# A change to a kernel

A Trainium2 kernel in raw Bass. Each change is traced through the code before it is run; then its result is given, and at the end why.

## The inputs

From the reference program:

~~~python
kernel_name = 'mk_flamingo_gated_d1_seqx_r2_82c4ff'
~~~

The reference program's inputs, by name, type and shape:

~~~text
x: float32 [2, 2048, 512]
ctx_1024: float32 [2, 128, 512]
mask_BxSxS2_bk0: bool [2, 2048, 128]
g_xattn: float32 [1]
g_ffn: float32 [1]
L0_xattn_Wq: float32 [512, 512]
L0_xattn_Wkv: float32 [512, 1024]
L0_xattn_Wproj: float32 [512, 512]
L0_xattn_bproj: float32 [512]
L0_ffn_W: float32 [32, 512, 512]
L0_ffn_b: float32 [32, 512]
L0_ffn_ids: int32 [8]
L0_ffn_weights: float32 [8]
~~~

## The kernel

This version passes the check below. Parts that the changes do not touch are left out, as marked.

~~~python
from contextlib import ExitStack
import numpy as np
import concourse.bass as bass
from concourse import mybir
def flamingo_program(nc, x, ctx_in, mask, g_attn, g_ffn, wq, wkv, wproj, bproj, ffn_w, ffn_b, ids,
                     weights, eye, out):
    F32, F32R, BF16, U8 = mybir.dt.float32, mybir.dt.float32r, mybir.dt.bfloat16, mybir.dt.uint8
    ALU, ACT = mybir.AluOpType, mybir.ActivationFunctionType
    P = 128
    B, N, C = x.shape
    M = ctx_in.shape[1]
    H = 16
    D = C // H
    SCALE = float(D) ** -0.5
    MASKED = -1e38
    EPS = 1e-5
    KB = C // P
    HG = P // D
    T = 4
    TOK = T * P
    CHUNKS = B * N // TOK
    UNITS = KB * T
    KROWS = 3 * D
    NK = ids.shape[0]
    REP = 16 * 3 * HG
    assert M == P and HG == 4 and KB == 4 and B == 2 and CHUNKS % 2 == 0
    x_v = x.rearrange("b (c t p) d -> b c p t d", t=T, p=P)
    out_v = out.rearrange("b (c t p) d -> b c p t d", t=T, p=P)
    mask_v = mask.rearrange("b (c t p) m -> b c p t m", t=T, p=P)
    ffn_v = ffn_w.rearrange("a (t p) d -> a p t d", p=P)
    ctx = ExitStack()
    with ctx:
        def sb(name, shape, dt, where=ctx):
            return where.enter_context(nc.sbuf_tensor(name, shape, dt))
        def sem(name):
            return ctx.enter_context(nc.semaphore(name))
        with ExitStack() as early:
            wq_raw = sb("wq_raw", [P, KB, C], F32, early)
        q_stack = sb("q_stack", [P, H, TOK], F32R)
        with ExitStack() as early:
            wkv_raw = sb("wkv_raw", [P, KB, 2 * C], F32, early)
# ... lines 42 to 52 left out
        with ExitStack() as early:
            ctx_sb = sb("ctx_sb", [P, B, C], F32, early)
            ctx_t = sb("ctx_t", [P, KB, B * M], F32, early)
            wp_raw = sb("wp_raw", [P, KB, C], F32, early)
        xres = [sb(f"xres{i}", [P, T, C], F32) for i in range(2)]
        xn_hi = sb("xn_hi", [P, KB, TOK], F32R)
        xn_lo = sb("xn_lo", [P, KB, TOK], F32R)
        xin = sb("xin", [P, T, C], F32)
        x1n = [sb(f"x1n{i}", [P, C], F32) for i in range(2)]
        wq_hi = sb("wq_hi", [P, KB, C], F32R)
        wq_lo = sb("wq_lo", [P, KB, C], F32R)
        wp_hi = sb("wp_hi", [P, KB, C], F32R)
        wp_lo = sb("wp_lo", [P, KB, C], F32R)
        wf_hi = sb("wf_hi", [P, KB, C], F32R)
        wf_lo = sb("wf_lo", [P, KB, C], F32R)
        k_stack = sb("k_stack", [P, B, H, M], F32R)
        v_sb = sb("v_sb", [P, B, C], F32)
        bias_p = sb("bias_p", [P, C], F32)
        bias_f = sb("bias_f", [P, C], F32)
        with ExitStack() as early:
            k_hi = sb("k_hi", [P, B * KB, M], F32R, early)
            k_lo = sb("k_lo", [P, B * KB, M], F32R, early)
        probs = [sb(f"probs{i}", [P, HG, M + 1], F32) for i in range(4)]
        b_raw = [sb(f"b_raw{i}", [P, C], F32) for i in range(2)]
        q_hi = [sb(f"q_hi{i}", [P, TOK], F32R) for i in range(2)]
        q_lo = [sb(f"q_lo{i}", [P, TOK], F32R) for i in range(2)]
        scores = [sb(f"scores{i}", [P, HG, M + 1], F32) for i in range(2)]
        probs_t = [sb(f"probs_t{i}", [P, HG, P], F32) for i in range(2)]
        neg_max = sb("neg_max", [P, 4, HG], F32)
# ... lines 82 to 101 left out
        bank = [ctx.enter_context(nc.psum_tensor(f"bank{i}", [P, TOK], F32)) for i in range(8)]
        S_BANK, PT_BANK, O_BANK = (0, 1), (2, 3), 4
        PROJ_BANK, Q_BANK, FFN_BANK = 5, 6, 7
        XT_BANKS = (6, 7, 6, 7)
        WF_BANKS = (5, 7, 5, 7)
        s_ident, s_gates, s_ctx = sem("ident_in"), sem("gates_in"), sem("ctx_in")
        s_wkv, s_wq, s_wp = sem("wkv_in"), sem("wq_in"), sem("wp_in")
        s_w, s_wmix = [sem("w_in0"), sem("w_in1")], sem("w_mixed")
        x_in, mask_in = sem("x_in"), sem("mask_in")
        res_in = [sem("res_in0"), sem("res_in1")]
        setup_v, setup_p = sem("setup_v"), sem("setup_p")
        s_tanh, s_ctxt_mm, s_ctxt = sem("tanh_ready"), sem("ctx_t_mm"), sem("ctx_t_ready")
        s_k_mm, s_v_mm, s_v = sem("k_mm"), sem("v_mm"), sem("v_ready")
        s_khi, s_klo, s_kst = sem("k_hi_ready"), sem("k_lo_ready"), sem("k_stack_in")
        s_wqs, s_wph, s_wpl = sem("wq_split"), sem("wp_hi_ready"), sem("wp_lo_ready")
        s_wft_mm, s_wf = sem("wf_t_mm"), sem("wf_hi_ready")
        stat1, rstd1, xn_ready = sem("stat1"), sem("rstd1"), sem("xn_ready")
        xt_mm, xt_hi, xt_lo = sem("xt_mm"), sem("xt_hi"), sem("xt_lo")
        q_mm, qh_ready, ql_ready = sem("q_mm"), sem("qh_ready"), sem("ql_ready")
        q_in = [sem(f"q_in{g}") for g in range(KB)]
        mask_ready = sem("mask_ready")
        st_mm, st_read, exp_ready = sem("st_mm"), sem("st_read"), sem("exp_ready")
# ... lines 124 to 126 left out
        res_ready = sem("res_ready")
        pj_mm, x1_ready, stat2 = sem("pj_mm"), sem("x1_ready"), sem("stat2")
        rstd2, h_ready, x1b_ready = sem("rstd2"), sem("h_ready"), sem("x1b_ready")
        ht_mm, ht_hi, ht_lo = sem("ht_mm"), sem("ht_hi"), sem("ht_lo")
        ff_mm, ffn_bank_read = sem("ff_mm"), sem("ffn_bank_read")
        stored = sem("stored")
        passed = sem("passed")
        block = ctx.enter_context(nc.Block())
        def wait_apart(engine, signal, value):
            engine.wait_ge(signal, value)
            engine.sem_inc(passed)
        def in_steps(engine, step):
            loops = (CHUNKS - 4) // 2
            step(0, 0, before=False)
            with engine.Fori(0, loops) as i:
                step(i, 1)
                step(i, 2)
            step(loops, 1)
            step(loops, 2, ahead=False)
            step(loops + 1, 1, after=False, ahead=False)
            step(loops + 1, 2, units=False, after=False, ahead=False)
        def in_range(j, before, units, after):
            return before if j < 0 else units if j < UNITS else after
        def chunk_of(view, i, k):
            c = i + k // 2
            if isinstance(c, int):
                return view[k % 2, c]
            return view[k % 2, bass.ds(c, 1)].rearrange("o p t d -> (o p) t d")
        @block.sync
        def _(sp):
            def load_x(i, k):
                sp.dma_start(xin[:], chunk_of(x_v, i, k)).then_inc(x_in, 16)
            def load_mask(i, k):
                sp.dma_start(mask_u8[:], chunk_of(mask_v, i, k)).then_inc(mask_in, 16)
            def load_res(i, k):
                sp.dma_start(xres[k % 2][:], chunk_of(x_v, i, k)).then_inc(res_in[k % 2], 16)
            def copy_q(c, g):
                wait_apart(sp, qh_ready, 4 * c + g + 1)
                wait_apart(sp, ql_ready, 4 * c + g + 1)
                for block_no, part in enumerate((q_hi, q_lo, q_hi)):
                    for h in range(HG):
                        sp.dma_start(q_stack[D * block_no:D * block_no + D, HG * g + h, :].bitcast(F32),
                                     part[g % 2][D * h:D * h + D, :].bitcast(F32)).then_inc(q_in[g], 16)
            def load_adapter(k):
                a = sp.value_load(ids[k:k + 1].unsqueeze(0), min_val=0, max_val=ffn_w.shape[0] - 1)
                if k >= 2:
                    sp.wait_ge(s_wmix, 2 * (k - 1))
                sp.dma_start(w_raw[k % 2][:], ffn_v[bass.ds(a, 1)].rearrange(
                    "o p t d -> (o p) t d")).then_inc(s_w[k % 2], 16)
                sp.dma_start(b_raw[k % 2][:], ffn_b[bass.ds(a, 1), :].rearrange(
                    "o d -> (o d)").partition_broadcast(P)).then_inc(s_w[k % 2], 16)
            sp.dma_start(ident_sb[:], eye[:, :]).then_inc(s_ident, 16)
            sp.dma_start(ctx_sb[:], ctx_in.rearrange("b p d -> p b d")).then_inc(s_ctx, 16)
            load_x(0, 0)
            sp.dma_start(wkv_raw[:], wkv.rearrange("(k p) n -> p k n", p=P)).then_inc(s_wkv, 16)
            sp.dma_start(wq_raw[:], wq.rearrange("(k p) n -> p k n", p=P)).then_inc(s_wq, 16)
            load_mask(0, 0)
            sp.dma_start(gates[:, 0:1], g_attn.partition_broadcast(P)).then_inc(s_gates, 16)
            sp.dma_start(gates[:, 1:2], g_ffn.partition_broadcast(P)).then_inc(s_gates, 16)
            sp.dma_start(mix[:], weights.partition_broadcast(P)).then_inc(s_gates, 16)
            sp.dma_start(bias_p[:], bproj.partition_broadcast(P)).then_inc(s_gates, 16)
            sp.dma_start(wp_raw[:], wproj.rearrange("(k p) n -> p k n", p=P)).then_inc(s_wp, 16)
            sp.wait_ge(mask_ready, 1)
            load_mask(0, 1)
            sp.wait_ge(s_khi, KB)
            sp.wait_ge(s_klo, KB)
            stack = k_stack[:].bitcast(F32).rearrange("p b (g h) m -> p (b g) h m", h=HG)
            for block_no, part in enumerate((k_hi, k_hi, k_lo)):
                for h in range(HG):
                    sp.dma_start(stack[D * block_no:D * block_no + D, :, h, :],
                                 part[D * h:D * h + D, :, :].bitcast(F32)).then_inc(s_kst, 16)
            sp.wait_ge(xt_mm, 4)
            load_x(0, 1)
            load_adapter(0)
            sp.wait_ge(s_wqs, 2)
            for g in range(KB):
                copy_q(0, g)
# ... lines 204 to 208 left out
            load_adapter(2)
            def step(i, k, before=True, units=True, after=True, ahead=True):
                s = 2 * i + k
                for g in range(KB):
                    if g == 0 and ahead:
                        wait_apart(sp, xt_mm, 4 * s + 8)
                        load_x(i, k + 2)
                    if not before and g < 3:
                        load_adapter(3 + 2 * g)
                        if g < 2:
                            load_adapter(4 + 2 * g)
                    if after:
                        wait_apart(sp, st_mm, UNITS * s + T * g + T)
                        copy_q(s + 1, g)
                    if g == 2 and ahead:
                        wait_apart(sp, mask_ready, s + 2)
                        load_mask(i, k + 2)
                    if before:
                        for t in ((), (0,), (1,), (2, 3))[g]:
                            wait_apart(sp, ffn_bank_read, 4 * s + t + 1)
                            sp.dma_start(chunk_of(out_v, i, k - 1)[:, t, :],
                                         xres[(k - 1) % 2][:, t, :]).then_inc(stored, 16)
                if before and after:
                    wait_apart(sp, stored, 64 * s)
                    load_res(i, k + 1)
# ... lines 234 to 236 left out
        def _(pool):
            def convert_mask(c, k):
                wait_apart(pool, mask_in, 16 * c + 16)
                nc.gpsimd.tensor_scalar(mask_bf[k % 2][:], mask_u8[:], MASKED, None,
                                        ALU.mult).then_inc(mask_ready, 1)
            def rstd_x(c):
                pool.wait_ge(stat1, 6 * c + 6)
                nc.gpsimd.tensor_tensor(rs1[:], ve1[:], m_half[:], ALU.pow).then_inc(rstd1, 1)
            def norm_x(c, t):
                wait_apart(pool, rstd1, c + 1)
                nc.gpsimd.tensor_scalar(xin[:, t, :], xin[:, t, :], nm1[:, t:t + 1],
                                        rs1[:, t:t + 1], ALU.add, ALU.mult).then_inc(xn_ready, 1)
            def divide(s, j):
                pool.wait_ge(inv_ready, UNITS * s + j + 1)
                nc.gpsimd.tensor_tensor(probs[j % 4][:, :, 0:M], probs[j % 4][:, :, 0:M],
                                        z_inv[:, j % 4, :].unsqueeze(2).to_broadcast([P, HG, M]),
                                        ALU.mult).then_inc(norm_ready, 1)
# ... lines 254 to 262 left out
            divide(0, 0)
            def step(i, k, before=True, units=True, after=True, ahead=True):
                s = 2 * i + k
                def add_bias(t):
                    pool.wait_ge(res_in[k % 2], 16 * (i + k // 2) + 16)
                    if not before:
                        pool.wait_ge(setup_v, 2)
                    nc.gpsimd.tensor_tensor(xres[k % 2][:, t, :], xres[k % 2][:, t, :], bias_p[:],
                                            ALU.add).then_inc(res_ready, 1)
                for g in range(KB):
                    for p in range(T):
                        j = T * g + p
                        if in_range(j + 1, before, units, after):
                            divide(s, j + 1)
                        if p == 0 and units and g >= 1:
                            add_bias(g - 1)
                        if (g, p) == (1, 2) and after:
                            if before:
                                pool.wait_ge(st_read, UNITS * s)
                            convert_mask(s + 1, k + 1)
                        if p == 2 and before:
                            f, xr = 4 * s - 4 + g, xres[(k - 1) % 2][:, g, :]
                            pool.wait_ge(stat2, 3 * f + 3)
                            nc.gpsimd.tensor_tensor(rs2[:, g:g + 1], ve2[:, g:g + 1], m_half[:, g:g + 1],
                                                    ALU.pow).then_inc(rstd2, 1)
                            wait_apart(pool, rstd2, f + 1)
                            nc.gpsimd.tensor_scalar(x1n[g % 2][:], xr, nm2[:, g:g + 1],
                                                    rs2[:, g:g + 1], ALU.add, ALU.mult).then_inc(h_ready, 1)
                        if p == 3 and before:
                            pool.wait_ge(h_ready, f + 1)
                            nc.gpsimd.tensor_tensor(xr, xr, bias_f[:], ALU.add).then_inc(x1b_ready, 1)
                        if g == 3 and ahead:
                            if p == 0:
                                rstd_x(s + 2)
                            norm_x(s + 2, p)
                if units:
                    add_bias(T - 1)
                if not before:
                    pool.wait_ge(s_wmix, 2 * NK)
            in_steps(pool, step)
        @block.scalar
        def _(act):
            def xt_high(c, banks):
                for t in range(T):
                    act.wait_ge(xt_mm, 4 * c + t + 1)
                    nc.scalar.copy(xn_hi[:, :, t * P:t * P + P],
                                   bank[banks[t]][:].rearrange("p (k n) -> p k n", k=KB)).then_inc(xt_hi, 1)
            def q_high(c, g, src):
                act.wait_ge(q_mm, 4 * c + g + 1)
                if g >= 2:
                    act.wait_ge(q_in[g - 2], REP * c + REP)
                elif not (isinstance(c, int) and c == 0):
                    act.wait_ge(q_in[g + 2], REP * c)
                nc.scalar.copy(q_hi[g % 2][:], bank[src][:]).then_inc(qh_ready, 1)
            def exponentials(s, j, first):
                act.wait_ge(st_read, UNITS * s + j + 1)
                if not (first and j < 4):
                    act.wait_ge(pt_mm, UNITS * s + j - 3)
                for h in range(HG):
                    last = nc.scalar.activation(probs[j % 4][:, h, :], scores[j % 2][:, h, :], ACT.Exp,
                                                bias=neg_max[:, j % 4, h:h + 1], scale=-1.0,
                                                accum_out=z_sum[:, j % 4, h:h + 1])
                last.then_inc(exp_ready, 1)
            act.wait_ge(s_gates, 64)
            nc.scalar.activation(tanh_g[:], gates[:], ACT.Tanh).then_inc(s_tanh, 1)
            for b in range(B):
                act.wait_ge(s_ctxt_mm, b + 1)
                nc.scalar.copy(ctx_t[:, :, b * M:b * M + M],
                               bank[4 + b][:].rearrange("p (k n) -> p k n", k=KB)).then_inc(s_ctxt, 1)
            xt_high(0, range(T))
            act.wait_ge(s_wq, 16)
            nc.scalar.copy(wq_hi[:], wq_raw[:]).then_inc(s_wqs, 1)
            for g in range(KB):
                act.wait_ge(s_k_mm, g + 1)
                nc.scalar.copy(k_hi[:].rearrange("p (b g) m -> p g b m", b=B)[:, g],
                               bank[g][:, 0:B * M].rearrange("p (b m) -> p b m", b=B)).then_inc(s_khi, 1)
            for g in range(KB):
                q_high(0, g, g)
            for b in range(B):
                act.wait_ge(s_v_mm, b + 1)
                nc.scalar.copy(v_sb[:, b, :], bank[6 + b][:]).then_inc(s_v, 1)
            act.wait_ge(setup_v, 3)
            nc.scalar.copy(wp_hi[:], wp_raw[:]).then_inc(s_wph, 1)
            exponentials(0, 0, True)
            exponentials(0, 1, True)
            def step(i, k, before=True, units=True, after=True, ahead=True):
                s = 2 * i + k
                def move_probs(j):
                    act.wait_ge(pt_mm, UNITS * s + j + 1)
                    if before or j >= 2:
                        act.wait_ge(u_mm, UNITS * s + j - 1)
                    nc.scalar.copy(probs_t[j % 2][:].rearrange("p h n -> p (h n)"),
                                   bank[PT_BANK[j % 2]][:]).then_inc(pt_ready, 1)
                def o_high(g):
                    act.wait_ge(u_mm, UNITS * s + T * g + T)
                    nc.scalar.copy(o_hi[(k + g // KB) % 2][:, g % KB, :], bank[O_BANK][:]).then_inc(oh_ready, 1)
                for g in range(KB):
                    for p in range(T):
                        j = T * g + p
                        if in_range(j + 2, before, units, after):
                            exponentials(s, j + 2, not before)
                        if units:
                            move_probs(j)
                        if p == 0 and in_range(j - 1, before, units, after):
                            o_high(g - 1)
                        if j == 0 and after:
                            xt_high(s + 1, XT_BANKS)
                        if p == 3:
                            if before:
                                act.wait_ge(ht_mm, 4 * s - 4 + g + 1)
                                nc.scalar.copy(h_hi[g % 2][:], bank[FFN_BANK][:].rearrange(
                                    "p (k n) -> p k n", k=KB)).then_inc(ht_hi, 1)
                            if after:
                                q_high(s + 1, g, Q_BANK)
                if not before:
                    for o in range(KB):
                        act.wait_ge(s_wft_mm, o + 1)
                        nc.scalar.copy(wf_hi[:, o, :], bank[WF_BANKS[o]][:]).then_inc(s_wf, 1)
            in_steps(act, step)
        @block.vector
        def _(dve):
            def stats_x(c, t):
                dve.wait_ge(x_in, 16 * c + 16)
                nc.vector.bn_stats(bn1[:, t, :], xin[:, t, :]).then_inc(stat1, 1)
                if t == T - 1:
                    wait_apart(dve, stat1, 6 * c + 4)
                    for u in range(T):
                        last = nc.vector.bn_aggr(mv1[:, u, :], bn1[:, u, :])
                    last.then_inc(stat1, 1)
                    dve.wait_ge(stat1, 6 * c + 5)
                    nc.vector.tensor_scalar(nm1[:], mv1[:, :, 0], -1.0, None, ALU.mult)
                    nc.vector.tensor_scalar(ve1[:], mv1[:, :, 1], EPS, None, ALU.add).then_inc(stat1, 1)
            def xt_low(c, banks):
                for t in range(T):
                    dve.wait_ge(xt_hi, 4 * c + t + 1)
                    part = slice(t * P, t * P + P)
                    nc.vector.tensor_tensor(xn_lo[:, :, part], bank[banks[t]][:].rearrange("p (k n) -> p k n", k=KB),
                                            xn_hi[:, :, part].bitcast(F32), ALU.subtract).then_inc(xt_lo, 1)
            def q_low(c, g, src):
                dve.wait_ge(qh_ready, 4 * c + g + 1)
                nc.vector.tensor_tensor(q_lo[g % 2][:], bank[src][:], q_hi[g % 2][:].bitcast(F32),
                                        ALU.subtract).then_inc(ql_ready, 1)
            def mask_scores(s, k, j, first):
                c = j // UNITS
                wait_apart(dve, mask_ready, s + c + 1)
                wait_apart(dve, st_mm, UNITS * s + j + 1)
                if not (first and j < 2):
                    wait_apart(dve, exp_ready, UNITS * s + j - 1)
                for h in range(HG):
                    last = nc.vector.tensor_tensor_reduce(
                        out=scores[j % 2][:, h, 0:M], in0=bank[S_BANK[j % 2]][:, h * M:h * M + M],
                        in1=mask_bf[(k + c) % 2][:, j % T, :], scale=-SCALE, scalar=0.0,
                        op0=ALU.add, op1=ALU.min, accum_out=neg_max[:, j % 4, h:h + 1])
                last.then_inc(st_read, 1)
            def invert(s, j):
                dve.wait_ge(exp_ready, UNITS * s + j + 1)
                nc.vector.reciprocal(z_inv[:, j % 4, :], z_sum[:, j % 4, :]).then_inc(inv_ready, 1)
            def mix_adapter(k):
                dve.wait_ge(s_w[k % 2], 32 * (k // 2) + 32)
                if k == 0:
                    dve.wait_ge(setup_v, 1)
                    nc.vector.tensor_scalar(w_acc[:], w_raw[0][:], mix[:, 0:1], None, ALU.mult).then_inc(s_wmix, 1)
                    nc.vector.tensor_scalar(bias_f[:], b_raw[0][:], mix[:, 0:1], None, ALU.mult).then_inc(s_wmix, 1)
                    return
                dve.wait_ge(s_wmix, 2 * k)
                flat = lambda a: a[:].rearrange("p k n -> p (k n)")
                nc.vector.scalar_tensor_tensor(out=flat(w_acc), in0=flat(w_raw[k % 2]), scalar=mix[:, k:k + 1],
                                               in1=flat(w_acc), op0=ALU.mult, op1=ALU.add).then_inc(s_wmix, 1)
                nc.vector.scalar_tensor_tensor(out=bias_f[:], in0=b_raw[k % 2][:], scalar=mix[:, k:k + 1],
                                               in1=bias_f[:], op0=ALU.mult, op1=ALU.add).then_inc(s_wmix, 1)
            for i in range(2):
                nc.vector.memset(scores[i][:, :, M:M + 1], 0.0)
            for t in range(T):
                stats_x(0, t)
            dve.wait_ge(s_tanh, 1)
            nc.vector.tensor_scalar(mix[:], mix[:], tanh_g[:, 1:2], None, ALU.mult).then_inc(setup_v, 1)
            nc.vector.tensor_scalar(bias_p[:], bias_p[:], tanh_g[:, 0:1], None, ALU.mult).then_inc(setup_v, 1)
            xt_low(0, range(T))
            dve.wait_ge(s_wqs, 1)
            nc.vector.tensor_tensor(wq_lo[:], wq_raw[:], wq_hi[:].bitcast(F32), ALU.subtract).then_inc(s_wqs, 1)
            for g in range(KB):
                dve.wait_ge(s_khi, g + 1)
                nc.vector.tensor_tensor(k_lo[:].rearrange("p (b g) m -> p g b m", b=B)[:, g],
                                        bank[g][:, 0:B * M].rearrange("p (b m) -> p b m", b=B),
                                        k_hi[:].bitcast(F32).rearrange("p (b g) m -> p g b m", b=B)[:, g],
                                        ALU.subtract).then_inc(s_klo, 1)
            q_low(0, 0, 0)
            q_low(0, 1, 1)
            dve.wait_ge(s_wp, 16)
            nc.vector.tensor_scalar(wp_raw[:], wp_raw[:], tanh_g[:, 0:1], None, ALU.mult).then_inc(setup_v, 1)
            q_low(0, 2, 2)
            q_low(0, 3, 3)
# ... lines 455 to 460 left out
            invert(0, 0)
            dve.wait_ge(s_wph, 1)
            nc.vector.tensor_tensor(wp_lo[:], wp_raw[:], wp_hi[:].bitcast(F32), ALU.subtract).then_inc(s_wpl, 1)
            invert(0, 1)
            def step(i, k, before=True, units=True, after=True, ahead=True):
                s = 2 * i + k
                def o_low(g):
                    dve.wait_ge(oh_ready, KB * s + g + 1)
                    at = (k + g // KB) % 2
                    nc.vector.tensor_tensor(o_lo[at][:, g % KB, :], bank[O_BANK][:],
                                            o_hi[at][:, g % KB, :].bitcast(F32),
                                            ALU.subtract).then_inc(ol_ready, 1)
                def add_output(t):
                    xr = xres[(k - 1) % 2][:, t, :]
                    dve.wait_ge(ff_mm, 4 * s - 3 + t)
                    dve.wait_ge(x1b_ready, 4 * s - 3 + t)
                    nc.vector.tensor_tensor(xr, bank[FFN_BANK][:], xr, ALU.add).then_inc(ffn_bank_read, 1)
                for g in range(KB):
                    f, xr = 4 * s - 4 + g, xres[(k - 1) % 2][:, g, :]
                    for p in range(T):
                        j = T * g + p
                        if in_range(j + 3, before, units, after):
                            mask_scores(s, k, j + 3, not before)
                        if p == 0 and in_range(j - 1, before, units, after):
                            o_low(g - 1)
                        if j == 0 and after:
                            xt_low(s + 1, XT_BANKS)
                        if p == 1 and before:
                            dve.wait_ge(pj_mm, f + 1)
                            dve.wait_ge(res_ready, f + 1)
                            nc.vector.tensor_tensor(xr, bank[PROJ_BANK][:], xr, ALU.add).then_inc(x1_ready, 1)
                            dve.wait_ge(x1_ready, f + 1)
                            nc.vector.bn_stats(bn2[:, g, :], xr).then_inc(stat2, 1)
                            wait_apart(dve, stat2, 3 * f + 1)
                            nc.vector.bn_aggr(mv2[:, g, :], bn2[:, g, :]).then_inc(stat2, 1)
                            dve.wait_ge(stat2, 3 * f + 2)
                            nc.vector.tensor_scalar(nm2[:, g:g + 1], mv2[:, g, 0:1], -1.0, None, ALU.mult)
                            nc.vector.tensor_scalar(ve2[:, g:g + 1], mv2[:, g, 1:2], EPS, None,
                                                    ALU.add).then_inc(stat2, 1)
                        if g == 2 and ahead:
                            stats_x(s + 2, p)
                        if not before and p % 2 == 1 and 1 + 2 * g + p // 2 < NK:
                            mix_adapter(1 + 2 * g + p // 2)
                        if in_range(j + 2, before, units, after):
                            invert(s, j + 2)
                        if p == 2 and before and g >= 1:
                            add_output(g - 1)
                        if p == 3 and before:
                            dve.wait_ge(ht_hi, f + 1)
                            nc.vector.tensor_tensor(h_lo[g % 2][:], bank[FFN_BANK][:].rearrange(
                                "p (k n) -> p k n", k=KB), h_hi[g % 2][:].bitcast(F32),
                                ALU.subtract).then_inc(ht_lo, 1)
                        if p == 3 and after:
                            q_low(s + 1, g, Q_BANK)
                if before:
                    add_output(T - 1)
                if not before:
                    for o in range(KB):
                        dve.wait_ge(s_wf, o + 1)
                        nc.vector.tensor_tensor(wf_lo[:, o, :], bank[WF_BANKS[o]][:], wf_hi[:, o, :].bitcast(F32),
                                                ALU.subtract).then_inc(ffn_bank_read, 1)
            in_steps(dve, step)
        @block.tensor
        def _(pe):
            mm = nc.tensor.matmul
            def split_product(dst, lhs_h, lhs_l, rhs_h, rhs_l, blocks=range(KB)):
                for k in blocks:
                    mm(dst, lhs_h(k), rhs_h(k), start=(k == 0), stop=False)
                    mm(dst, lhs_h(k), rhs_l(k), start=False, stop=False)
                    last = mm(dst, lhs_l(k), rhs_h(k), start=False, stop=(k == KB - 1))
                return last
            def transpose_x(c, t, dst):
                pe.wait_ge(xn_ready, 4 * c + t + 1)
                for k in range(KB):
                    last = nc.tensor.transpose(bank[dst][:, k * P:k * P + P], xin[:, t, k * P:k * P + P], ident)
                last.then_inc(xt_mm, 1)
            def queries(g, dst, blocks=range(KB)):
                cols = slice(g * P, g * P + P)
                return split_product(bank[dst][:], lambda k: wq_hi[:, k, cols], lambda k: wq_lo[:, k, cols],
                                     lambda k: xn_hi[:, k, :], lambda k: xn_lo[:, k, :], blocks)
            def unit_scores(s, k, j, first):
                c, g, t = j // UNITS, j % UNITS // T, j % T
                if t == 0:
                    pe.wait_ge(q_in[g], REP * (s + c) + REP)
                if not (first and j < 2):
                    pe.wait_ge(st_read, UNITS * s + j - 1)
                for h in range(HG):
                    last = mm(bank[S_BANK[j % 2]][:, h * M:h * M + M],
                              q_stack[0:KROWS, HG * g + h, t * P:t * P + P],
                              k_stack[0:KROWS, (k + c) % 2, HG * g + h, :], start=True, stop=True)
                last.then_inc(st_mm, 1)
            pe.wait_ge(s_ident, 16)
            pe.wait_ge(s_ctx, 16)
            for b in range(B):
                for k in range(KB):
                    last = nc.tensor.transpose(bank[4 + b][:, k * P:k * P + P], ctx_sb[:, b, k * P:k * P + P], ident)
                last.then_inc(s_ctxt_mm, 1)
            for t in range(T):
                transpose_x(0, t, t)
            pe.wait_ge(s_wkv, 16)
            pe.wait_ge(s_ctxt, B)
            for g in range(KB):
                pe.wait_ge(xt_lo, g + 1)
                for k in range(KB):
                    last = mm(bank[g][:, 0:B * M], wkv_raw[:, k, g * P:g * P + P], ctx_t[:, k, :],
                              start=(k == 0), stop=(k == KB - 1))
                last.then_inc(s_k_mm, 1)
            pe.wait_ge(s_wqs, 2)
            for g in range(KB):
                pe.wait_ge(s_klo, g + 1)
                queries(g, g).then_inc(q_mm, 1)
            for b in range(B):
                for k in range(KB):
                    last = mm(bank[6 + b][:], ctx_t[:, k, b * M:b * M + M], wkv_raw[:, k, C:2 * C],
                              start=(k == 0), stop=(k == KB - 1))
                last.then_inc(s_v_mm, 1)
            pe.wait_ge(s_kst, 16 * 3 * HG)
            pe.wait_ge(ql_ready, 2)
            for j in range(3):
                unit_scores(0, 0, j, True)
            pe.wait_ge(ql_ready, 4)
            pe.wait_ge(s_v, B)
            def step(i, k, before=True, units=True, after=True, ahead=True):
                s = 2 * i + k
                def transpose_probs(j):
                    pe.wait_ge(norm_ready, UNITS * s + j + 1)
                    if before or j >= 2:
                        pe.wait_ge(pt_ready, UNITS * s + j - 1)
                    for h in range(HG):
                        last = nc.tensor.transpose(bank[PT_BANK[j % 2]][:, h * P:h * P + P],
                                                   probs[j % 4][:, h, 0:M], ident)
                    last.then_inc(pt_mm, 1)
                def products(j):
                    c, g, t = j // UNITS, j % UNITS // T, j % T
                    pe.wait_ge(pt_ready, UNITS * s + j + 1)
                    if t == 0 and (before or j > 0):
                        pe.wait_ge(ol_ready, KB * s + j // T)
                    for h in range(HG):
                        at = D * (HG * g + h)
                        last = mm(bank[O_BANK][D * h:D * h + D, t * P:t * P + P],
                                  v_sb[:, (k + c) % 2, at:at + D], probs_t[j % 2][:, h, :],
                                  start=True, stop=True, skip_group_check=True)
                    last.then_inc(u_mm, 1)
                def project(t, blocks):
                    part, at = slice(t * P, t * P + P), (k - 1) % 2
                    return split_product(bank[PROJ_BANK][:], lambda q: o_hi[at][:, q, part],
                                         lambda q: o_lo[at][:, q, part], lambda q: wp_hi[:, q, :],
                                         lambda q: wp_lo[:, q, :], blocks)
                def adapt(t):
                    pe.wait_ge(ht_lo, 4 * s - 3 + t)
                    split_product(bank[FFN_BANK][:], lambda q: h_hi[t % 2][:, q, :],
                                  lambda q: h_lo[t % 2][:, q, :], lambda q: wf_hi[:, q, :],
                                  lambda q: wf_lo[:, q, :]).then_inc(ff_mm, 1)
                for g in range(KB):
                    f = 4 * s - 4 + g
                    for p in range(T):
                        j = T * g + p
                        if in_range(j + 3, before, units, after):
                            unit_scores(s, k, j + 3, not before)
                        if units:
                            transpose_probs(j)
                        if in_range(j - 1, before, units, after):
                            products(j - 1)
                        if j == 0:
                            if after:
                                if before:
                                    pe.wait_ge(ffn_bank_read, 4 * s)
                                pe.wait_ge(ql_ready, 4 * s + 4)
                                transpose_x(s + 1, 0, XT_BANKS[0])
                                transpose_x(s + 1, 1, XT_BANKS[1])
                            if before:
                                pe.wait_ge(ol_ready, KB * s)
                                pe.wait_ge(s_wpl, 1)
                                project(g, range(KB // 2))
                            if after:
                                for t in (2, 3):
                                    pe.wait_ge(xt_lo, 4 * s + 4 + t - 1)
                                    transpose_x(s + 1, t, XT_BANKS[t])
                            if before:
                                project(g, range(KB // 2, KB)).then_inc(pj_mm, 1)
                        elif p == 0 and before:
                            pe.wait_ge(x1_ready, f)
                            project(g, range(KB)).then_inc(pj_mm, 1)
                        if g == 0 and p in (1, 2) and after:
                            if p == 1:
                                pe.wait_ge(xt_lo, 4 * s + 8)
                                queries(g, Q_BANK, range(KB // 2))
                            else:
                                queries(g, Q_BANK, range(KB // 2, KB)).then_inc(q_mm, 1)
                        if g >= 1 and p == 1 and before:
                            adapt(g - 1)
                        if g >= 1 and p == 2 and after:
                            pe.wait_ge(ql_ready, 4 * s + 4 + g)
                            queries(g, Q_BANK, range(KB - 1))
                        if p == 3 and before:
                            pe.wait_ge(h_ready, f + 1)
                            pe.wait_ge(ffn_bank_read, 4 * s + g)
                            for q in range(KB):
                                last = nc.tensor.transpose(bank[FFN_BANK][:, q * P:q * P + P],
                                                           x1n[g % 2][:, q * P:q * P + P], ident)
                            last.then_inc(ht_mm, 1)
                        if g >= 1 and p == 3 and after:
                            queries(g, Q_BANK, range(KB - 1, KB)).then_inc(q_mm, 1)
                if before:
                    adapt(T - 1)
                if not before:
                    pe.wait_ge(s_wmix, 2 * NK)
                    for q in range(KB):
                        if q >= 2:
                            pe.wait_ge(ffn_bank_read, q - 1)
                        for o in range(KB):
                            last = nc.tensor.transpose(bank[WF_BANKS[q]][:, o * P:o * P + P],
                                                       w_acc[:, o, q * P:q * P + P], ident)
                        last.then_inc(s_wft_mm, 1)
            in_steps(pe, step)
_INS = ['x', 'ctx_1024', 'mask_BxSxS2_bk0', 'g_xattn', 'g_ffn', 'L0_xattn_Wq', 'L0_xattn_Wkv',
        'L0_xattn_Wproj', 'L0_xattn_bproj', 'L0_ffn_W', 'L0_ffn_b', 'L0_ffn_ids', 'L0_ffn_weights']
def kernel(**inputs):
# ... lines 679 to 682 left out
    def add(name, a):
        arrays[name] = a
        args.append(nc.dram_tensor(name, a.shape, mybir.dt.from_np(a.dtype), kind="ExternalInput").ap())
# ... lines 686 to 690 left out
    args.append(nc.dram_tensor("out_0", shape, mybir.dt.float32, kind="ExternalOutput").ap())
# ... lines 692 to 695 left out
~~~

## The check

Each version is built for the chip and then run in the instruction-level simulator with its race detector on. The run must end, and the outputs must be finite and agree with the reference within bounds. A version can fail by a data race, a semaphore race, a deadlock, NaN or inf, wrong values, a read of memory that it has not written, or a refusal by the build. The simulator fills memory that was never written with NaN and refuses most reads of bytes that still belong to an earlier tile. The race detector takes semaphore waits and drains, with what follows from them, as order. Queue order serves between TensorE's matmuls and transposes, except in the row-tile case below; on another engine it does not order a compute instruction's write after an earlier compute instruction's read, whatever the distance. It also counts as data races, when nothing orders them, two engines on one PSUM bank and 32-partition quadrant, reads included; two matmuls from different row tiles of one tiling mode into one bank and quadrant; and two Pool instructions in which different Q7 cores both read or both write the same 16 partitions, the cores being counted from each operand's start partition. A wait on an engine's compute instruction covers its earlier compute instructions. Most reads of SBUF or PSUM bytes last written under another tensor's name are refused, padding included.

## Change 1, to the kernel above

~~~diff
--- before.py
+++ after.py
@@ -22,7 +22,7 @@
     UNITS = KB * T
     KROWS = 3 * D
     NK = ids.shape[0]
-    REP = 16 * 3 * HG
+    REP = 16 * 3
     assert M == P and HG == 4 and KB == 4 and B == 2 and CHUNKS % 2 == 0
     x_v = x.rearrange("b (c t p) d -> b c p t d", t=T, p=P)
     out_v = out.rearrange("b (c t p) d -> b c p t d", t=T, p=P)
@@ -63,9 +63,11 @@
         wq_lo = sb("wq_lo", [P, KB, C], F32R)
         wp_hi = sb("wp_hi", [P, KB, C], F32R)
         wp_lo = sb("wp_lo", [P, KB, C], F32R)
+        with ExitStack() as early:
+            wk_sb = sb("wk_sb", [P, KB, C], F32, early)
         wf_hi = sb("wf_hi", [P, KB, C], F32R)
         wf_lo = sb("wf_lo", [P, KB, C], F32R)
-        k_stack = sb("k_stack", [P, B, H, M], F32R)
+        k_stack = sb("k_stack", [P, HG, B * KB, M], F32R)
         v_sb = sb("v_sb", [P, B, C], F32)
         bias_p = sb("bias_p", [P, C], F32)
         bias_f = sb("bias_f", [P, C], F32)
@@ -105,7 +107,7 @@
         XT_BANKS = (6, 7, 6, 7)
         WF_BANKS = (5, 7, 5, 7)
         s_ident, s_gates, s_ctx = sem("ident_in"), sem("gates_in"), sem("ctx_in")
-        s_wkv, s_wq, s_wp = sem("wkv_in"), sem("wq_in"), sem("wp_in")
+        s_wkv, s_wq, s_wp, s_wk = sem("wkv_in"), sem("wq_in"), sem("wp_in"), sem("wk_ready")
         s_w, s_wmix = [sem("w_in0"), sem("w_in1")], sem("w_mixed")
         x_in, mask_in = sem("x_in"), sem("mask_in")
         res_in = [sem("res_in0"), sem("res_in1")]
@@ -135,6 +137,8 @@
         def wait_apart(engine, signal, value):
             engine.wait_ge(signal, value)
             engine.sem_inc(passed)
+        def by_channel(a):
+            return a.rearrange("p k (g d h) -> p (k g) h d", h=HG, d=D)
         def in_steps(engine, step):
             loops = (CHUNKS - 4) // 2
             step(0, 0, before=False)
@@ -164,9 +168,8 @@
                 wait_apart(sp, qh_ready, 4 * c + g + 1)
                 wait_apart(sp, ql_ready, 4 * c + g + 1)
                 for block_no, part in enumerate((q_hi, q_lo, q_hi)):
-                    for h in range(HG):
-                        sp.dma_start(q_stack[D * block_no:D * block_no + D, HG * g + h, :].bitcast(F32),
-                                     part[g % 2][D * h:D * h + D, :].bitcast(F32)).then_inc(q_in[g], 16)
+                    sp.dma_start(q_stack[D * block_no:D * block_no + D, HG * g:HG * g + HG, :].bitcast(F32),
+                                 part[g % 2][:].bitcast(F32)).then_inc(q_in[g], 16)
             def load_adapter(k):
                 a = sp.value_load(ids[k:k + 1].unsqueeze(0), min_val=0, max_val=ffn_w.shape[0] - 1)
                 if k >= 2:
@@ -190,11 +193,9 @@
             load_mask(0, 1)
             sp.wait_ge(s_khi, KB)
             sp.wait_ge(s_klo, KB)
-            stack = k_stack[:].bitcast(F32).rearrange("p b (g h) m -> p (b g) h m", h=HG)
             for block_no, part in enumerate((k_hi, k_hi, k_lo)):
-                for h in range(HG):
-                    sp.dma_start(stack[D * block_no:D * block_no + D, :, h, :],
-                                 part[D * h:D * h + D, :, :].bitcast(F32)).then_inc(s_kst, 16)
+                sp.dma_start(k_stack[D * block_no:D * block_no + D, :, :, :].bitcast(F32),
+                             part[:].bitcast(F32)).then_inc(s_kst, 16)
             sp.wait_ge(xt_mm, 4)
             load_x(0, 1)
             load_adapter(0)
@@ -331,7 +332,7 @@
                                bank[4 + b][:].rearrange("p (k n) -> p k n", k=KB)).then_inc(s_ctxt, 1)
             xt_high(0, range(T))
             act.wait_ge(s_wq, 16)
-            nc.scalar.copy(wq_hi[:], wq_raw[:]).then_inc(s_wqs, 1)
+            nc.scalar.copy(by_channel(wq_hi[:]), wq_raw[:].rearrange("p k (g h d) -> p (k g) h d", h=HG, d=D)).then_inc(s_wqs, 1)
             for g in range(KB):
                 act.wait_ge(s_k_mm, g + 1)
                 nc.scalar.copy(k_hi[:].rearrange("p (b g) m -> p g b m", b=B)[:, g],
@@ -437,9 +438,15 @@
             dve.wait_ge(s_tanh, 1)
             nc.vector.tensor_scalar(mix[:], mix[:], tanh_g[:, 1:2], None, ALU.mult).then_inc(setup_v, 1)
             nc.vector.tensor_scalar(bias_p[:], bias_p[:], tanh_g[:, 0:1], None, ALU.mult).then_inc(setup_v, 1)
+            dve.wait_ge(s_wkv, 16)
+            for k in range(KB):
+                last = nc.vector.tensor_copy(wk_sb[:, k, :].rearrange("p (g d h) -> p g h d", h=HG, d=D),
+                                             wkv_raw[:, k, 0:C].rearrange("p (g h d) -> p g h d", h=HG, d=D))
+            last.then_inc(s_wk, 1)
             xt_low(0, range(T))
             dve.wait_ge(s_wqs, 1)
-            nc.vector.tensor_tensor(wq_lo[:], wq_raw[:], wq_hi[:].bitcast(F32), ALU.subtract).then_inc(s_wqs, 1)
+            nc.vector.tensor_tensor(by_channel(wq_lo[:]), wq_raw[:].rearrange("p k (g h d) -> p (k g) h d", h=HG, d=D),
+                                    by_channel(wq_hi[:].bitcast(F32)), ALU.subtract).then_inc(s_wqs, 1)
             for g in range(KB):
                 dve.wait_ge(s_khi, g + 1)
                 nc.vector.tensor_tensor(k_lo[:].rearrange("p (b g) m -> p g b m", b=B)[:, g],
@@ -523,10 +530,12 @@
         @block.tensor
         def _(pe):
             mm = nc.tensor.matmul
-            def split_product(dst, lhs_h, lhs_l, rhs_h, rhs_l, blocks=range(KB)):
+            def split_product(dst, lhs_h, lhs_l, rhs_h, rhs_l, blocks=range(KB), beside=iter(())):
                 for k in blocks:
                     mm(dst, lhs_h(k), rhs_h(k), start=(k == 0), stop=False)
+                    next(beside, None)
                     mm(dst, lhs_h(k), rhs_l(k), start=False, stop=False)
+                    next(beside, None)
                     last = mm(dst, lhs_l(k), rhs_h(k), start=False, stop=(k == KB - 1))
                 return last
             def transpose_x(c, t, dst):
@@ -534,10 +543,10 @@
                 for k in range(KB):
                     last = nc.tensor.transpose(bank[dst][:, k * P:k * P + P], xin[:, t, k * P:k * P + P], ident)
                 last.then_inc(xt_mm, 1)
-            def queries(g, dst, blocks=range(KB)):
+            def queries(g, dst, blocks=range(KB), beside=iter(())):
                 cols = slice(g * P, g * P + P)
                 return split_product(bank[dst][:], lambda k: wq_hi[:, k, cols], lambda k: wq_lo[:, k, cols],
-                                     lambda k: xn_hi[:, k, :], lambda k: xn_lo[:, k, :], blocks)
+                                     lambda k: xn_hi[:, k, :], lambda k: xn_lo[:, k, :], blocks, beside)
             def unit_scores(s, k, j, first):
                 c, g, t = j // UNITS, j % UNITS // T, j % T
                 if t == 0:
@@ -545,10 +554,12 @@
                 if not (first and j < 2):
                     pe.wait_ge(st_read, UNITS * s + j - 1)
                 for h in range(HG):
-                    last = mm(bank[S_BANK[j % 2]][:, h * M:h * M + M],
-                              q_stack[0:KROWS, HG * g + h, t * P:t * P + P],
-                              k_stack[0:KROWS, (k + c) % 2, HG * g + h, :], start=True, stop=True)
-                last.then_inc(st_mm, 1)
+                    product = mm(bank[S_BANK[j % 2]][:, h * M:h * M + M],
+                                 q_stack[0:KROWS, HG * g + h, t * P:t * P + P],
+                                 k_stack[0:KROWS, h, (k + c) % 2 * KB + g, :], start=True, stop=True)
+                    if h == HG - 1:
+                        product.then_inc(st_mm, 1)
+                    yield product
             pe.wait_ge(s_ident, 16)
             pe.wait_ge(s_ctx, 16)
             for b in range(B):
@@ -559,10 +570,12 @@
                 transpose_x(0, t, t)
             pe.wait_ge(s_wkv, 16)
             pe.wait_ge(s_ctxt, B)
+            pe.wait_ge(s_wk, 1)
             for g in range(KB):
                 pe.wait_ge(xt_lo, g + 1)
                 for k in range(KB):
-                    last = mm(bank[g][:, 0:B * M], wkv_raw[:, k, g * P:g * P + P], ctx_t[:, k, :],
+                    last = mm(bank[g][:, 0:B * M],
+                              wk_sb[:, k, g * P:g * P + P], ctx_t[:, k, :],
                               start=(k == 0), stop=(k == KB - 1))
                 last.then_inc(s_k_mm, 1)
             pe.wait_ge(s_wqs, 2)
@@ -574,10 +587,11 @@
                     last = mm(bank[6 + b][:], ctx_t[:, k, b * M:b * M + M], wkv_raw[:, k, C:2 * C],
                               start=(k == 0), stop=(k == KB - 1))
                 last.then_inc(s_v_mm, 1)
-            pe.wait_ge(s_kst, 16 * 3 * HG)
+            pe.wait_ge(s_kst, 16 * 3)
             pe.wait_ge(ql_ready, 2)
             for j in range(3):
-                unit_scores(0, 0, j, True)
+                for product in unit_scores(0, 0, j, True):
+                    pass
             pe.wait_ge(ql_ready, 4)
             pe.wait_ge(s_v, B)
             def step(i, k, before=True, units=True, after=True, ahead=True):
@@ -601,22 +615,24 @@
                                   v_sb[:, (k + c) % 2, at:at + D], probs_t[j % 2][:, h, :],
                                   start=True, stop=True, skip_group_check=True)
                     last.then_inc(u_mm, 1)
-                def project(t, blocks):
+                def project(t, blocks, beside):
                     part, at = slice(t * P, t * P + P), (k - 1) % 2
                     return split_product(bank[PROJ_BANK][:], lambda q: o_hi[at][:, q, part],
                                          lambda q: o_lo[at][:, q, part], lambda q: wp_hi[:, q, :],
-                                         lambda q: wp_lo[:, q, :], blocks)
-                def adapt(t):
+                                         lambda q: wp_lo[:, q, :], blocks, beside)
+                def adapt(t, beside):
                     pe.wait_ge(ht_lo, 4 * s - 3 + t)
                     split_product(bank[FFN_BANK][:], lambda q: h_hi[t % 2][:, q, :],
                                   lambda q: h_lo[t % 2][:, q, :], lambda q: wf_hi[:, q, :],
-                                  lambda q: wf_lo[:, q, :]).then_inc(ff_mm, 1)
+                                  lambda q: wf_lo[:, q, :], range(KB), beside).then_inc(ff_mm, 1)
                 for g in range(KB):
                     f = 4 * s - 4 + g
                     for p in range(T):
                         j = T * g + p
                         if in_range(j + 3, before, units, after):
-                            unit_scores(s, k, j + 3, not before)
+                            beside = unit_scores(s, k, j + 3, not before)
+                        else:
+                            beside = iter(())
                         if units:
                             transpose_probs(j)
                         if in_range(j - 1, before, units, after):
@@ -631,27 +647,27 @@
                             if before:
                                 pe.wait_ge(ol_ready, KB * s)
                                 pe.wait_ge(s_wpl, 1)
-                                project(g, range(KB // 2))
+                                project(g, range(KB // 2), beside)
                             if after:
                                 for t in (2, 3):
                                     pe.wait_ge(xt_lo, 4 * s + 4 + t - 1)
                                     transpose_x(s + 1, t, XT_BANKS[t])
                             if before:
-                                project(g, range(KB // 2, KB)).then_inc(pj_mm, 1)
+                                project(g, range(KB // 2, KB), beside).then_inc(pj_mm, 1)
                         elif p == 0 and before:
                             pe.wait_ge(x1_ready, f)
-                            project(g, range(KB)).then_inc(pj_mm, 1)
+                            project(g, range(KB), beside).then_inc(pj_mm, 1)
                         if g == 0 and p in (1, 2) and after:
                             if p == 1:
                                 pe.wait_ge(xt_lo, 4 * s + 8)
-                                queries(g, Q_BANK, range(KB // 2))
+                                queries(g, Q_BANK, range(KB // 2), beside)
                             else:
-                                queries(g, Q_BANK, range(KB // 2, KB)).then_inc(q_mm, 1)
+                                queries(g, Q_BANK, range(KB // 2, KB), beside).then_inc(q_mm, 1)
                         if g >= 1 and p == 1 and before:
-                            adapt(g - 1)
+                            adapt(g - 1, beside)
                         if g >= 1 and p == 2 and after:
                             pe.wait_ge(ql_ready, 4 * s + 4 + g)
-                            queries(g, Q_BANK, range(KB - 1))
+                            queries(g, Q_BANK, range(KB - 1), beside)
                         if p == 3 and before:
                             pe.wait_ge(h_ready, f + 1)
                             pe.wait_ge(ffn_bank_read, 4 * s + g)
@@ -660,9 +676,11 @@
                                                            x1n[g % 2][:, q * P:q * P + P], ident)
                             last.then_inc(ht_mm, 1)
                         if g >= 1 and p == 3 and after:
-                            queries(g, Q_BANK, range(KB - 1, KB)).then_inc(q_mm, 1)
-                if before:
-                    adapt(T - 1)
+                            queries(g, Q_BANK, range(KB - 1, KB), beside).then_inc(q_mm, 1)
+                        if g == T - 1 and p == 3 and before:
+                            adapt(g, beside)
+                        for product in beside:
+                            pass
                 if not before:
                     pe.wait_ge(s_wmix, 2 * NK)
                     for q in range(KB):
~~~

### Trace

1. The hunks, in order.
- `REP` goes from 192 to 48; it scales the waits on `q_in[g]`.
- New early tensor `wk_sb` [128,4,512] F32 sits under `wf_hi`; `k_stack` becomes [P, HG, B*KB, M].
- New semaphore `s_wk`; new helper `by_channel`.
- `copy_q`: three DMAs instead of twelve, into `q_stack`.
- K stacking: three DMAs instead of twelve, on `s_kst`.
- `wq_hi` and `wq_lo` are written with permuted columns.
- DVE fills `wk_sb` from `wkv_raw` and increments `s_wk`.
- `split_product`, `queries`, `project` and `adapt` take an iterator `beside`.
- `unit_scores` becomes a generator: `st_mm` rises on its fourth product. Banks 0 and 1.
- K products read `wk_sb` after a wait on `s_wk`; the `s_kst` wait becomes 48.
- In `step`, scores of unit j+3 are drawn from `beside`, the remainder at the end of the iteration. The last `adapt` moves into g=3, p=3.

2. Space. `wk_sb` takes 4*512*4 = 8192 bytes per partition, released before `wf_hi`, also 8192 bytes, is allocated. `k_stack` keeps 4*8*128*4 = 16384 bytes, as 2*16*128*4 did. There is no growth at all.

3. Is `wf_hi` written while `wk_sb` is still read? ACT writes it after `act.wait_ge(s_wft_mm, o + 1)`, which PE raises at the end of step 0, after its K products. `wk_sb` itself is written by four `tensor_copy` instructions covering all g, h, d, with `last.then_inc(s_wk, 1)`; PE has `pe.wait_ge(s_wk, 1)`. The DVE read of `wkv_raw` follows `dve.wait_ge(s_wkv, 16)`. Whatever overlays `wkv_raw` had to follow the PE V products, and those now follow `s_wk`. Ordered.

4. Does the permutation agree on both sides? Column 4d+h of group g in `wq_hi` takes original column 32h+d. `wk_sb` does the same. So `q_hi` row 4d+h is channel d of head h. The DMA destination [32,4,512] walks d, h, token, and the source [128,512] walks 4d+h, token: equal element order, 65536 elements each. For K, destination [32,4,8,128] walks d, h, (b g), m and the source [128,8,128] walks 4d+h, (b g), m. The read `k_stack[0:KROWS, h, (k + c) % 2 * KB + g, :]` picks b*4+g. The values match.

5. Are the operands legal? On the SBUF side each DMA steps partitions in dim 0 only, as the Trainium skill's DMA engine page demands; 32 and 128 are both divisible by 16. Whether the builder takes differing shapes of equal count is not printed. The ACT and DVE accesses have three free dims: (k g) step 128, h step 1, d step 4; k merges with g since 4*128 = 512. Within a three-dim pattern.

6. Counts: `q_in[g]` gets 3*16 = 48 per chunk, and PE waits `REP * (s + c) + REP` = 48 for chunk 0 and 96 for chunk 1. ACT before reusing `q_hi[0]` for g=2 waits `q_in[0]` at 48. `s_kst` gets 48 and PE waits 48. All consistent.

7. PE accumulation: score products go to banks 0 and 1 with start and stop both set, while the interrupted groups are in banks 5, 6 or 7. The Trainium skill's PSUM page limits the bit clearing to the bank written, so an open group in another bank survives.

8. Now the moved waits. The prologue drains units 0, 1, 2 with `for product in unit_scores(0, 0, j, True)`, so `st_mm` reaches 3. First call is `step(0, 0, before=False)`, with units, after and ahead true. Question: can PE pass iteration j=0 without having issued unit 3?
 - `beside = unit_scores(s, k, j + 3, not before)` creates the generator for unit 3; nothing is issued.
 - `transpose_probs(0)` waits `norm_ready` 1, which Pool's prologue `divide(0, 0)` gives, fed by `invert(0, 0)`. Passed.
 - `products(-1)` is skipped, since before is false.
 - `pe.wait_ge(ql_ready, 4)` holds already; `transpose_x(1, 0, 6)` and `transpose_x(1, 1, 7)` are issued once `xn_ready` allows.
 - `if before: ... project(...)` is skipped, so no `next(beside, None)` runs.
 - `for t in (2, 3): pe.wait_ge(xt_lo, 4 * s + 4 + t - 1)`: with s=0, t=2 this wants 5.

9. Who raises `xt_lo` to 5? The prologue `xt_low(0, range(T))` gives 4. The fifth comes from `xt_low(s + 1, XT_BANKS)` in DVE's step 0, j=0. Ahead of it in the same iteration stands `mask_scores(s, k, j + 3, not before)`, that is unit 3, which does `wait_apart(dve, st_mm, UNITS * s + j + 1)` with j=3: `st_mm` >= 4. `st_mm` is 3 and only the fourth product of unit 3 raises it. On PE that product comes after the wait on `xt_lo`: the earliest draw is `for product in beside` at the end of iteration 0. DVE waits for PE and PE for DVE; both queues take their waits in order.

10. Can anything else free it? `st_mm` is incremented only in `unit_scores`, `xt_lo` only in `xt_low`. Left-out lines 455 to 460 belong to DVE's prologue; the printed step still asks for unit 3 and for chunk 1's `xt_low` in that order. In the version before, unit 3 was issued at the head of iteration 0. No schedule escapes the cycle.

11. Remaining places, briefly. In step 1, j=0, `pe.wait_ge(ol_ready, KB * s)` wants 4, while DVE's step 0 gives 3 and its `o_low(-1)` stands behind `mask_scores` of unit 3 again: the same cycle, if it were reached. At g=3, p=3 `adapt(g, beside)` waits `ht_lo` 4s after `queries` has drawn only two of the four products of unit 18, and DVE's `ht_lo` stands behind its mask of unit 18: a third cycle. The draws at p=1 and p=2 wait on results of earlier iterations and close.

12. Weighing: the layout half (permuted weights, merged DMAs, 48 counts) holds as printed; a small risk is that the builder objects to the DMA shapes. The delayed score products make a cycle in the first step that is met on every schedule, before any output. The forecast is a hang, with PE on `xt_lo` >= 5 and DVE on `st_mm` >= 4.

Verdict before the run: it deadlocks (chance of passing: 3 in 100).

### Result

The version deadlocked.

~~~text
DeadlockException: Deadlock detected!
simulate(): machine quiescent with 20 timeline(s) still parked — deadlock:
  core 0 I-1459: parked on SemWait { wait: SyncWait { sync_type: semaphore, id: 133, ant_name: Some("xt_mm"), wait_mode: sem_ge_imm, wait_value: Some(7), wait_reg: None }, receive_overhead_ns: 8 }
  core 0 I-174: parked on SemWait { wait: SyncWait { sync_type: semaphore, id: 133, ant_name: Some("xt_mm"), wait_mode: sem_ge_imm, wait_value: Some(8), wait_reg: None }, receive_overhead_ns: 0 }
  core 0 I-2749: parked on SemWait { wait: SyncWait { sync_type: semaphore, id: 144, ant_name: Some("st_mm"), wait_mode: sem_ge_imm, wait_value: Some(4), wait_reg: None }, receive_overhead_ns: 11 }
  core 0 I-4836: parked on SemWait { wait: SyncWait { sync_type: semaphore, id: 135, ant_name: Some("xt_lo"), wait_mode: sem_ge_imm, wait_value: Some(5), wait_reg: None }, receive_overhead_ns: 12 }
  core 0 I-751: parked on SemWait { wait: SyncWait { sync_type: semaphore, id: 147, ant_name: Some("inv_ready"), wait_mode: sem_ge_imm, wait_value: Some(3), wait_reg: None }, receive_overhead_ns: 35 }
[cut]
~~~

## Trying a fix

Steps 8 to 11 hold: PE is I-4836 on `xt_lo` 5, DVE I-2749 on `st_mm` 4; the other printed waits follow, and the message is cut. Unit 3 must be issued before PE's waits at j=0, and unit 18 before `adapt`'s `ht_lo` wait.

~~~diff
--- before.py
+++ after.py
@@ -639,4 +639,6 @@
                             products(j - 1)
                         if j == 0:
+                            for product in beside:
+                                pass
                             if after:
                                 if before:
@@ -678,8 +680,8 @@
                         if g >= 1 and p == 3 and after:
                             queries(g, Q_BANK, range(KB - 1, KB), beside).then_inc(q_mm, 1)
+                        for product in beside:
+                            pass
                         if g == T - 1 and p == 3 and before:
                             adapt(g, beside)
-                        for product in beside:
-                            pass
                 if not before:
                     pe.wait_ge(s_wmix, 2 * NK)
~~~

Units 3 and 18 now raise `st_mm` before PE waits on DVE work behind their masks. Other iterations wait only on earlier ones, so their interleaving stays. No semaphore count or allocation changes. The run has shown that the build takes the new DMA shapes; what remains unproved are values from the permuted layout and races that the hang hid. Both look sound from the code, which outweighs the doubt. Chance of passing: 88 in 100.

The patched version passed the check.

The run confirms both drains together, and the permuted values; neither hunk was tested alone, and the patched version was not run on a chip. The patch cures the fault. At j=0 only the `xt_lo` and `ol_ready` waits need unit 3 first, not all of "PE's waits". It gives up interleaving unit 3 with `project`, and the last two products of unit 18 with the last `adapt`. In steps with `before`, placing `o_low` ahead of `mask_scores` on DVE could keep the first of these.

## Why change 1 failed

The rule comes from the code: each queue takes its waits in order, so an increment that another engine needs has to be issued before any wait which that engine can satisfy only afterwards. Before the change `unit_scores` issued its matmuls at the call, at the head of the iteration and ahead of all these waits. A chip would hang too; the Trainium skill's page on hangs names unsatisfiable semaphore waits as a cause.

The trace in hindsight. The forecast was right, by the real cause. Steps 8 to 10 decided it. Step 11's further cycles also recount correctly from the code; the failing run stopped before either. The patched version removes both: the drain at j=0 serves every step that issues unit 3, and the other drain now precedes `adapt`. That the simulator started settles step 5's doubt about DMA shapes of equal count: the build took them. Step 3's remark on what overlays `wkv_raw` leaned on left-out lines. The failing run ended too early to confirm the permuted values of step 4; the patched version keeps that layout and passes.

To carry over. When a call that issued instructions at once becomes a generator drawn later, list every wait the queue now meets before the last draw, and check that no engine must first see that generator's semaphore increment to satisfy one. Do this separately for the first step, where the calls that draw may be skipped, and for points that draw only part of it.
